# A change to a kernel

A Trainium2 kernel in Tile for eight cores. Each change is traced through the code before it is run; then its result is given, and at the end why.

## The inputs

From the reference program:

~~~python
kernel_name = 'mk_sandwich_d1_jaxref_r4_4ada02'
~~~

The reference program's inputs, by name, type and shape, before any split over the cores:

~~~text
L0_attn_x: bfloat16 [2, 2048, 256]
L0_attn_g: bfloat16 [1]
L0_attn_uv_w: bfloat16 [1152, 256]
L0_attn_gamma: bfloat16 [2, 128]
L0_attn_beta: bfloat16 [2, 128]
L0_attn_w_rel: bfloat16 [511]
L0_attn_o_w: bfloat16 [256, 512]
L0_attn_res_scale: bfloat16 [256]
L0_ffn_gate_weight: bfloat16 [32, 256]
L0_ffn_e_score_correction_bias: bfloat16 [32]
L0_ffn_experts_gate_up: bfloat16 [32, 256, 256]
L0_ffn_experts_down: bfloat16 [32, 256, 128]
L0_ffn_shared_gate_w: bfloat16 [256, 256]
L0_ffn_shared_up_w: bfloat16 [256, 256]
L0_ffn_shared_down_w: bfloat16 [256, 256]
~~~

## The kernel

This version passes the check below.

~~~python
import numpy as np
import ml_dtypes
from contextlib import ExitStack
from concourse import mybir, bass, masks
from concourse.libnrt import PhysicalAddress, get_dma_mask_from_physical, logical_to_physical_core_id
BF = mybir.dt.bfloat16
F = mybir.dt.float32
AF = mybir.ActivationFunctionType
OP = mybir.AluOpType
AX = mybir.AxisListType
L, D, E, S, NE, I, T = 2048, 256, 512, 128, 32, 128, 512
P = 128
NEG = -1e30
CT = ((0,), (1,), (2,), (3,))
CN = (128, 128, 128, 128)
def input_shard_spec():
    return {"L0_attn_x": ("core_a", ("core_b", "hbm"), None)}
def _rope_table():
    half = S // 2
    freq = (10000.0 ** (np.arange(half) / half)).astype(np.float32)
    pos = np.arange(L, dtype=np.float32)
    ang = (pos[:, None] * freq[None]).astype(np.float32).astype(np.float64)
    c, s = np.cos(ang), np.sin(ang)
    t = np.concatenate([c, s, -s], 1).reshape(4, 4, P, 192)
    tab = np.ascontiguousarray(t.transpose(0, 2, 1, 3)).reshape(4, P, 768)
    flat = np.ascontiguousarray(np.concatenate([c, s], 1).reshape(4, 512, 128).transpose(0, 2, 1))
    return tab.astype(ml_dtypes.bfloat16), flat.astype(ml_dtypes.bfloat16)
def _targets(arm):
    me = arm.logical % 4
    out = []
    for d in range(1, 4):
        dst = logical_to_physical_core_id(arm.logical - me + (me ^ d), arm.node_id_4, trn_type="TRN2")
        mask = get_dma_mask_from_physical(arm.pa.phys, dst)
        assert mask == 0xFFFF and dst // 8 == arm.pa.phys // 8
        out.append((dst, mask))
    return out
def kernel(tc, ins, outs):
    nc = tc.nc
    tab, flat = _rope_table()
    cs_d = nc.inline_tensor(tab, name="ropetab")
    cst_d = nc.inline_tensor(flat, name="ropeflat")
    flag_d = nc.inline_tensor(np.repeat(np.array([[0.0], [0.0], [0.0], [1.0]] * 2, dtype=np.float32), P, 1), name="qflag")
    rev_d = nc.dram_tensor("wext", [1024], BF)
    comb_d = [nc.dram_tensor("combd%d" % i, [NE, n], BF) for i, n in enumerate(CN)]
    xb = ins["L0_attn_x"][0]
    uvw = ins["L0_attn_uv_w"]
    def bcast1(ap, n):
        return ap.rearrange("(o a) -> o a", o=1).to_broadcast([P, n])
    with ExitStack() as es:
        cst = es.enter_context(tc.tile_pool(name="cst", bufs=1))
        work = es.enter_context(tc.tile_pool(name="work", bufs=2))
        work3 = es.enter_context(tc.tile_pool(name="work3", bufs=4))
        psA = es.enter_context(tc.tile_pool(name="psA", bufs=4, space=bass.MemoryType.PSUM))
        psB = es.enter_context(tc.tile_pool(name="psB", bufs=2, space=bass.MemoryType.PSUM))
        psC = es.enter_context(tc.tile_pool(name="psC", bufs=2, space=bass.MemoryType.PSUM))
        def bankA(dt=F):
            return psA.tile([P, 512 if dt == F else 1024], dt, name="bankA", tag="bankA")
        def bankB(dt=F):
            return psB.tile([P, 512 if dt == F else 1024], dt, name="bankB", tag="bankB")
        def bankC(dt=F):
            return psC.tile([P, 512 if dt == F else 1024], dt, name="bankC", tag="bankC")
        uvT = cst.tile([P, 2, 1152], BF, name="uvT")
        xo = cst.tile([P, 4, D], BF, name="xo")
        csq = cst.tile([P, 4, 192], BF, name="csq")
        csT = cst.tile([P, 512], BF, name="csT")
        ident = cst.tile([P, P], BF, name="ident")
        gb = cst.tile([P, 2, 2, S], BF, name="gb")
        gsc = cst.tile([P, 1], BF, name="gsc")
        w510 = cst.tile([P, 1], BF, name="w510")
        flg = cst.tile([P, 1], F, name="flg")
        rsc = cst.tile([P, D], BF, name="rsc")
        ebias = cst.tile([P, NE], BF, name="ebias")
        Tb = cst.tile([P, 896], BF, name="Tb")
        w4 = cst.tile([P, 4], BF, name="w4")
        xv = xb.rearrange("(t p) h -> p t h", p=P)
        nc.sync.dma_start(out=xo[:, 0:2, :], in_=xv[:, 0:2, :])
        nc.scalar.dma_start(out=xo[:, 2:4, :], in_=xv[:, 2:4, :])
        nc.sync.dma_start_transpose(out=uvT[:], in_=uvw[:, :])
        nc.gpsimd.dma_start(out=gsc[:], in_=bcast1(ins["L0_attn_g"][:], 1))
        nc.gpsimd.dma_start(out=gb[:, 0], in_=ins["L0_attn_gamma"][:, :].rearrange("(o a) s -> o a s", o=1).to_broadcast([P, 2, S]))
        nc.gpsimd.dma_start(out=gb[:, 1], in_=ins["L0_attn_beta"][:, :].rearrange("(o a) s -> o a s", o=1).to_broadcast([P, 2, S]))
        pid = nc.scalar.partition_id()
        quarter = nc.scalar.snap(pid % 4)
        nc.scalar.dma_start(out=csq[:], in_=cs_d[bass.ds(quarter, 1), :, :].rearrange("o p (t s) -> p (o t) s", t=4))
        nc.scalar.dma_start(out=csT[:], in_=cst_d[bass.ds(quarter, 1), :, :].rearrange("o p t -> p (o t)"))
        nc.scalar.dma_start(out=w510[:], in_=bcast1(ins["L0_attn_w_rel"][510:511], 1))
        nc.scalar.dma_start(out=flg[:], in_=flag_d[bass.ds(pid, 1), :].rearrange("o p -> p o"))
        owT = cst.tile([P, 4, D], BF, name="owT")
        gtT = cst.tile([P, 2, NE], BF, name="gtT")
        sgT = cst.tile([P, 2, 256], BF, name="sgT")
        suT = cst.tile([P, 2, 256], BF, name="suT")
        sdT = cst.tile([P, 2, 256], BF, name="sdT")
        guT = cst.tile([P, 2, 8192], BF, name="guT")
        dnT = cst.tile([P, 8192], BF, name="dnT")
        def late_loads():
            guf = ins["L0_ffn_experts_gate_up"][:, :, :].rearrange("e i h -> (e i) h")
            dnf = ins["L0_ffn_experts_down"][:, :, :].rearrange("e h i -> (e h) i")
            def gu(c):
                for b in range(c * 2048, (c + 1) * 2048, 1024 if c == 3 else 2048):
                    r = slice(b, b + (1024 if c == 3 else 2048))
                    nc.sync.dma_start_transpose(out=guT[:, :, r], in_=guf[r, :])
            def dn(c):
                r = slice(c * 2048, (c + 1) * 2048)
                nc.sync.dma_start_transpose(out=dnT[:, r].rearrange("p (o f) -> p o f", o=1), in_=dnf[r, :])
            nc.sync.dma_start_transpose(out=owT[:], in_=ins["L0_attn_o_w"][:, :])
            nc.sync.dma_start_transpose(out=gtT[:], in_=ins["L0_ffn_gate_weight"][:, :])
            gu(0)
            nc.sync.dma_start_transpose(out=sgT[:], in_=ins["L0_ffn_shared_gate_w"][:, :])
            nc.sync.dma_start_transpose(out=suT[:], in_=ins["L0_ffn_shared_up_w"][:, :])
            gu(1)
            gu(2)
            nc.sync.dma_start_transpose(out=sdT[:], in_=ins["L0_ffn_shared_down_w"][:, :])
            dn(0)
            gu(3)
            for c in range(1, 4):
                dn(c)
        mhalf = cst.tile([P, 8], F, name="mhalf")
        ones = cst.tile([P, P], BF, name="ones")
        nc.vector.memset(ones[:], 1.0)
        isq = float(1.0 / np.sqrt(np.float32(S)))
        bk = cst.tile([P, 1], F, name="bk")
        wf = cst.tile([P, 1], F, name="wf")
        cnt = [0]
        def small(n):
            cnt[0] += 1
            return cst.tile([P, n], F, name="sm%d" % cnt[0])
        def stats(srcs):
            n = len(srcs)
            cnt[0] += 1
            mv = cst.tile([P, n, 2], F, name="mv%d" % cnt[0])
            st = work.tile([P, n, 6], F, name="bnst%d" % n)
            for k, s in enumerate(srcs):
                nc.vector.bn_stats(st[:, k, :], s)
            for k in range(n):
                nc.vector.bn_aggr(mv[:, k, :], st[:, k, :])
            return mv
        def rms_scale(var, n):
            a, b, r = small(n), small(n), small(n)
            nc.vector.tensor_scalar(a[:], var, scalar1=1e-5, scalar2=1e-10, op0=OP.add, op1=OP.mult)
            nc.vector.tensor_tensor(a[:], a[:], var, op=OP.max)
            nc.gpsimd.tensor_tensor(b[:], a[:], mhalf[:, 0:n], op=OP.pow)
            nc.vector.tensor_scalar(r[:], b[:], scalar1=gsc[:, 0:1], scalar2=None, op0=OP.mult)
            return r
        def ln_scale(var, n):
            a, r = small(n), small(n)
            nc.gpsimd.tensor_scalar(a[:], var, scalar1=1e-5, scalar2=None, op0=OP.add)
            nc.gpsimd.tensor_tensor(r[:], a[:], mhalf[:, 0:n], op=OP.pow)
            return r
        def shift(mv, r, n):
            b = small(n)
            nc.vector.scalar_tensor_tensor(b[:], mv[:, :, 0], -1.0, r[:], op0=OP.mult, op1=OP.mult)
            return b
        def normed(out, src, r, b, k):
            nc.scalar.activation(out, src, AF.Identity, scale=r[:, k:k + 1], bias=b[:, k:k + 1])
        tabs = {}
        Bd = cst.tile([P, 2, 2, 64], BF, name="Bd")
        def rope_table(a):
            g_ = gb[:, 0, a:a + 1, :].to_broadcast([P, 4, S])
            gc, gs = (cst.tile([P, 4, S], BF, name="rope%s%d" % (x, a)) for x in "cs")
            nc.vector.tensor_tensor(gc[:].rearrange("p t (o s) -> p t o s", o=2), g_.rearrange("p t (o s) -> p t o s", o=2),
                                    csq[:, :, 0:64].rearrange("p t (o s) -> p t o s", o=1).to_broadcast([P, 4, 2, 64]), op=OP.mult)
            nc.vector.tensor_tensor(gs[:], g_, csq[:, :, 64:192], op=OP.mult)
            tabs[a] = gc, gs
        def beta_table():
            b4 = gb[:, 1].rearrange("p a (o s) -> p a o s", o=2)
            lo, hi = slice(0, 64), slice(64, 128)
            one = ident[lo, lo].rearrange("p (x o s) -> p x o s", x=1, o=1).to_broadcast([64, 2, 2, 64])
            nc.vector.tensor_tensor(Bd[lo], b4[lo], one, op=OP.mult)
            two = ident[hi, hi].rearrange("p (x s) -> p x s", x=1).to_broadcast([64, 2, 64])
            nc.vector.scalar_tensor_tensor(Bd[hi, :, 0, :], b4[hi, :, 1, :], -1.0, two, op0=OP.mult, op1=OP.mult)
            nc.vector.tensor_tensor(Bd[hi, :, 1, :], b4[hi, :, 0, :], two, op=OP.mult)
        def rope_mul(a, m):
            r = []
            for k, x in enumerate(tabs[a]):
                r.append(cst.tile([P, 4, S], BF, name="roped%d%d" % (a, k)))
                o, i, j = (y.rearrange("p t (o s) -> p t o s", o=2) for y in (r[k][:], m, x[:]))
                nc.vector.tensor_tensor(o[:, :, ::-1, :] if k else o, i, j, op=OP.mult)
            return r
        def rope_beta(a):
            acc = bankA()
            nc.tensor.matmul(acc[:], Bd[:, a].rearrange("p o s -> p (o s)"), csT[:], start=True, stop=False, skip_group_check=True)
            return acc
        def rope_sum(acc, r):
            for t in range(4):
                o = acc[:, t * P:(t + 1) * P]
                nc.tensor.matmul(o, r[0][:, t, :], ident[:], start=False, stop=False, skip_group_check=True)
            for t in range(4):
                o = acc[:, t * P:(t + 1) * P]
                nc.tensor.matmul(o, r[1][:, t, :], ident[:], start=False, stop=(t == 3), skip_group_check=True)
        kown = cst.tile([P, 512], BF, name="kown")
        krem = [cst.tile([P, 512], BF, name="krem%d" % d) for d in range(3)]
        vrem = [cst.tile([P, 4, 512], BF, name="vrem%d" % d, tag="vrem%d" % d) for d in range(3)]
        vown = cst.tile([P, 4, 512], BF, name="vown")
        xc = cst.tile([P, 4, D], BF, name="xc")
        xcT = cst.tile([P, 4, 2, P], BF, name="xcT")
        rsd = cst.tile([P, 4, P], BF, name="rsd")
        xnoT = cst.tile([P, 2, T], BF, name="xnoT")
        qT = cst.tile([P, T], BF, name="qT")
        uT = cst.tile([P, 4, T], BF, name="uT")
        mvo = cst.tile([P, 4, 2], F, name="mvo")
        class Own:
            def __init__(self, t0, n):
                self.t0, self.n, self.pv = t0, n, {}
            def centred(self):
                st = work.tile([P, self.n, 6], F, name="bno%d" % self.n)
                self.pt = [bankA(BF), bankA(BF)]
                for t in range(self.n):
                    nc.vector.bn_stats(st[:, t, :], xo[:, t, :])
                for t in range(self.n):
                    nc.vector.bn_aggr(mvo[:, t, :], st[:, t, :])
            def shifted(self, t):
                nc.vector.tensor_scalar(xc[:, t, :], xo[:, t, :], scalar1=mvo[:, t, 0:1], scalar2=None, op0=OP.subtract)
                for h in range(2):
                    nc.tensor.transpose(self.pt[t // 2][:, (2 * (t % 2) + h) * P:(2 * (t % 2) + h + 1) * P], xc[:, t, h * P:(h + 1) * P], ident)
            def lift(self, t, eng):
                (eng.copy if eng is nc.scalar else eng.tensor_copy)(xcT[:, t:t + 2, :, :].rearrange("p t h c -> p (t h c)"), self.pt[t // 2][:, 0:512])
            def scale(self):
                n = self.n
                mv = mvo[:, self.t0:self.t0 + n, :]
                a, b, r = small(n), small(n), small(n)
                self.r = r
                def last():
                    nc.vector.tensor_tensor(a[:], a[:], mv[:, :, 1], op=OP.max)
                    nc.gpsimd.tensor_tensor(b[:], a[:], mhalf[:, 0:n], op=OP.pow)
                    nc.gpsimd.tensor_scalar(r[:], b[:], scalar1=gsc[:, 0:1], scalar2=None, op0=OP.mult)
                nc.vector.tensor_scalar(a[:], mv[:, :, 1], scalar1=1e-10, scalar2=1e-15, op0=OP.mult, op1=OP.add)
                last()
            def flipx(self):
                for t in range(4):
                    nc.vector.tensor_scalar(rsd[:, t, :], ident[:], scalar1=self.r[:, t:t + 1], scalar2=None, op0=OP.mult)
                self.fx = [bankA(), bankB()]
                for h in range(2):
                    for t in range(4):
                        nc.tensor.matmul(self.fx[h][:, t * P:(t + 1) * P], xc[:, t, h * P:(h + 1) * P], rsd[:, t, :], start=True, stop=True)
            def liftx(self):
                nc.scalar.copy(xnoT[:, 0, :], self.fx[0][:])
                nc.vector.tensor_copy(xnoT[:, 1, :], self.fx[1][:])
            def base(self):
                pq = bankA()
                n = self.n
                for k in range(n):
                    for h in range(2):
                        nc.tensor.matmul(pq[:, k * P:(k + 1) * P], xcT[:, k, h, :], uvT[:, h, 1024:1152], start=(h == 0), stop=(h == 1))
                self.b = cst.tile([P, n, S], BF, name="base")
                for k in range(n):
                    nc.scalar.activation(self.b[:, k, :], pq[:, k * P:(k + 1) * P], AF.Silu, scale=self.r[:, k:k + 1])
            def vmul(self, t):
                pv = self.pv[t] = (bankB, bankB, bankC, bankA)[t]()
                for h in range(2):
                    nc.tensor.matmul(pv[:], xcT[:, t, h, :], uvT[:, h, 512:1024], start=(h == 0), stop=(h == 1))
            def vact(self, t):
                nc.scalar.activation(vown[:, t, :], self.pv[t][:], AF.Silu, scale=self.r[:, t:t + 1])
            def u(self, e):
                pu = bankB()
                for h in range(2):
                    nc.tensor.matmul(pu[:], uvT[:, h, e * P:(e + 1) * P], xnoT[:, h, :], start=(h == 0), stop=(h == 1))
                nc.scalar.activation(uT[:, e, :], pu[:], AF.Silu)
        xlr = cst.tile([P, 4, D], F, name="xlr")
        def residual(t0, n):
            lro = ln_scale(mvo[:, t0:t0 + n, 1], n)
            for k in range(n):
                t = t0 + k
                nc.gpsimd.tensor_scalar(xlr[:, t, :], xo[:, t, :], scalar1=mvo[:, t, 0:1], scalar2=lro[:, k:k + 1], op0=OP.subtract, op1=OP.mult)
                nc.gpsimd.tensor_tensor(xlr[:, t, :], xlr[:, t, :], rsc[:], op=OP.mult)
        class Attn:
            def __init__(self, ck):
                self.ck, self.n, self.i0 = ck, CN[ck], CT[ck][0] * P
                self.g = 512 // self.n
                self.units = (0, 1, 2, 3)
                self.av = None
                self.K = {}
            def scores(self, u):
                n, i0 = self.n, self.i0
                ps = bankC()
                b = self.units[u]
                for k in range(4):
                    o = ps[:, k * n:(k + 1) * n]
                    kk = krem[b - 1][:, k * P:(k + 1) * P] if b else kown[:, k * P:(k + 1) * P]
                    nc.tensor.matmul(o, kk, qT[:, i0:i0 + n], start=True, stop=(b != 3))
                    if b == 3:
                        hi = 511 - i0 + k * P
                        lo = hi - n
                        nc.tensor.matmul(o, ident[:], Td[:, hi:(lo if lo >= 0 else None):-1], start=False, stop=True)
                r = work3.tile([P, 512], BF, name="rr")
                nc.scalar.activation(r[:], ps[:], AF.Relu, scale=isq, bias=bk[:, 0:1])
                K = work3.tile([P, 512], BF, name="KK")
                nc.vector.tensor_tensor(K[:], r[:], r[:], op=OP.mult)
                self.K[u] = K
            def values(self, u):
                n = self.n
                if self.av is None:
                    self.av = [bankA() for _ in range(n // P)]
                s = self.units[u]
                for k in range(4):
                    vv = vrem[s - 1][:, k, :] if s else vown[:, k, :]
                    first = u == 0 and k == 0
                    last = u == len(self.units) - 1 and k == self.g - 1
                    for e in range(4):
                        b, o = (e * n) // 512, (e * n) % 512
                        nc.tensor.matmul(self.av[b][:, o:o + n], vv[:, e * P:(e + 1) * P], self.K[u][:, k * n:(k + 1) * n],
                                         start=(first and o == 0), stop=(last and o + n == 512), skip_group_check=True)
            def finish(self):
                n, i0 = self.n, self.i0
                uo = cst.tile([P, 4, n], BF, name="uo%d" % self.ck)
                m = 512 // n
                for b in range(len(self.av)):
                    nc.vector.tensor_tensor(uo[:, m * b:m * (b + 1), :], self.av[b][:].rearrange("p (a i) -> p a i", a=m), uT[:, m * b:m * (b + 1), i0:i0 + n], op=OP.mult)
                return uo
        x1 = cst.tile([P, 4, D], F, name="x1")
        late = {}
        gms, mks = [], []
        for ck in range(len(CT)):
            gms.append(cst.tile([P, 12], F, name="gm%d" % ck))
            mks.append(cst.tile([P, NE + 2], F, name="mk%d" % ck))
        ebh = cst.tile([P, NE], F, name="ebh")
        def post(ck, uo, res):
            ts_ = CT[ck]
            t0, nt, n = ts_[0], len(ts_), CN[ck]
            po = bankB()
            for k in range(nt):
                for e in range(4):
                    nc.tensor.matmul(po[:, k * D:(k + 1) * D], uo[:, e, k * P:(k + 1) * P], owT[:, e, :], start=(e == 0), stop=(e == 3))
            yield
            y = work.tile([P, nt, D], F, name="y%d" % nt, tag="y")
            nc.vector.tensor_tensor(y[:], po[:, 0:nt * D].rearrange("p (t h) -> p t h", t=nt), xlr[:, t0:t0 + nt, :], op=OP.add)
            if ck > 1:
                yield
            mv = stats([y[:, k, :] for k in range(nt)])
            ry = ln_scale(mv[:, :, 1], nt)
            z = work.tile([P, nt, D], F, name="z%d" % nt, tag="z")
            def scaled(o_, src, mv, r):
                nc.vector.tensor_scalar(o_, src, scalar1=mv[:, 0, 0:1], scalar2=r[:, 0:1], op0=OP.subtract, op1=OP.mult)
            yield
            if ck < 2:
                scaled(z[:, 0, :], y[:, 0, :], mv, ry)
            else:
                by = shift(mv, ry, nt)
                normed(z[:, 0, :], y[:, 0, :], ry, by, 0)
                yield
            (nc.gpsimd if ck > 1 else nc.vector).tensor_tensor(x1[:, t0:t0 + nt, :], z[:], xo[:, t0:t0 + nt, :], op=OP.add)
            yield
            mv = stats([x1[:, t, :] for t in ts_])
            rz = ln_scale(mv[:, :, 1], nt)
            x2 = work.tile([P, nt, D], F, name="x2%d" % nt, tag="x2")
            xh = work.tile([P, nt, D], BF, name="xh%d" % nt, tag="xh")
            xl = work.tile([P, nt, D], BF, name="xl%d" % nt, tag="xl")
            yield
            if ck < 2:
                for o_ in (xh, x2):
                    scaled(o_[:, 0, :], x1[:, t0, :], mv, rz)
            else:
                bz = shift(mv, rz, nt)
                for o_ in (xh, x2):
                    normed(o_[:, 0, :], x1[:, t0, :], rz, bz, 0)
                yield
            (nc.gpsimd if ck > 1 else nc.vector).tensor_tensor(xl[:], x2[:], xh[:], op=OP.subtract)
            xhT = cst.tile([P, 2, n], BF, name="xhT%d" % ck)
            xlT = cst.tile([P, 2, n], BF, name="xlT%d" % ck)
            res["x"] = xhT
            yield
            pt = bankB(BF)
            for q, src in ((0, xh), (1, xl)):
                for h in range(2):
                    for k in range(nt):
                        o = (2 * q + h) * n + k * P
                        nc.tensor.transpose(pt[:, o:o + P], src[:, k, h * P:(h + 1) * P], ident)
            nc.scalar.copy(xhT[:].rearrange("p h t -> p (h t)"), pt[:, 0:2 * n])
            nc.scalar.copy(xlT[:].rearrange("p h t -> p (h t)"), pt[:, 2 * n:4 * n])
            yield
            lg = bankB()
            for k in range(nt):
                m = 0
                for src in (xhT, xlT):
                    for h in range(2):
                        nc.tensor.matmul(lg[:, k * NE:(k + 1) * NE], src[:, h, k * P:(k + 1) * P], gtT[:, h, :], start=(m == 0), stop=(m == 3))
                        m += 1
            th = work.tile([P, NE], F, name="th")
            nc.scalar.activation(th[:], lg[:, 0:NE], AF.Tanh, scale=0.5)
            yield
            sfc = work.tile([P, NE], F, name="sfc")
            nc.vector.scalar_tensor_tensor(sfc[:], th[:], 0.5, ebh[:], op0=OP.mult, op1=OP.add)
            sco = work.tile([P, NE], F, name="sco")
            nc.vector.tensor_scalar(sco[:], th[:], scalar1=0.5, scalar2=0.5, op0=OP.mult, op1=OP.add)
            gm, mk = gms[ck], mks[ck]
            sf4 = sfc[:].rearrange("p (g k) -> p g k", k=4)
            nc.vector.tensor_reduce(gm[:, 0:8], sf4, axis=AX.X, op=OP.max)
            if ck:
                yield
            g8 = work.tile([P, 8], F, name="g8")
            nc.vector.max(g8[:], gm[:, 0:8])
            nc.vector.memset(g8[:, 4:8], NEG)
            gr = work.tile([P, 12], F, name="gr")
            nc.vector.match_replace(gr[:], g8[:], gm[:], 1e30)
            if ck:
                yield
            nc.vector.scalar_tensor_tensor(mk[:, 0:NE].rearrange("p (g k) -> p g k", k=4),
                                           gr[:, 0:8].rearrange("p (g o) -> p g o", o=1).to_broadcast([P, 8, 4]), 1e29, sf4, op0=OP.is_ge, op1=OP.mult)
            if not ck:
                yield
            e8 = work.tile([P, 8], F, name="e8")
            nc.vector.max(e8[:], mk[:, 0:NE])
            nc.vector.memset(e8[:, 6:8], NEG)
            if ck:
                yield
            er = work.tile([P, NE + 2], F, name="er")
            nc.vector.match_replace(er[:], e8[:], mk[:], 1e30)
            sm = work.tile([P, 1], F, name="sm")
            nc.vector.scalar_tensor_tensor(er[:, 0:NE], er[:, 0:NE], 1e29, sco[:], op0=OP.is_ge, op1=OP.mult, accum_out=sm[:])
            if ck:
                yield
            nc.vector.tensor_scalar(sm[:], sm[:], scalar1=1e-20, scalar2=0.4, op0=OP.add, op1=OP.mult)
            cb = work.tile([P, 1, NE], BF, name="cb")
            nc.vector.reciprocal(sm[:], sm[:])
            if ck:
                yield
            nc.vector.tensor_scalar(cb[:, 0, :], er[:, 0:NE], scalar1=sm[:, 0:1], scalar2=None, op0=OP.mult)
            yield
            pc = bankB(BF)
            for k in range(nt):
                nc.tensor.transpose(pc[0:NE, k * P:(k + 1) * P], cb[:, k, :], ident)
            combT = work.tile([NE, n], BF, name="combT%d" % nt, tag="combT")
            nc.vector.tensor_copy(combT[:], pc[0:NE, 0:n])
            q, cs_ = (nc.sync, 4) if ck else (nc.gpsimd, 2)
            q.dma_start(out=comb_d[ck][:, :], in_=combT[:])
            yield
            if ck < 2:
                Cb = cst.tile([P, NE, n], BF, name="Cb%d" % ck)
            else:
                if ck == 2:
                    late["Cb"] = cst.tile([P, 2, NE, n], BF, name="Cb23")
                Cb = late["Cb"][:, ck - 2]
            for c in range(cs_):
                r = slice(c * NE // cs_, (c + 1) * NE // cs_)
                q.dma_start(out=Cb[:, r, :], in_=comb_d[ck][r, :].rearrange("(o e) t -> o e t", o=1).to_broadcast([P, NE // cs_, n]))
            yield
            res["C"] = Cb
            yield
        LAG = 18
        hpool = es.enter_context(tc.tile_pool(name="hpool", bufs=LAG + 2))
        class Moe:
            NU = (NE + 2) // 2
            def __init__(self, ck, res, on_dve):
                self.ck, self.res, self.on_dve = ck, res, on_dve
                self.acc = None
                self.h, self.pend = {}, []
            def gateup(self, u):
                x = self.res["x"]
                pg = bankA()
                for which in range(2):
                    for k in range(2):
                        m = u * 2 + k
                        o = which * 256 + k * P
                        for h in range(2):
                            if m < 2:
                                w = (sgT, suT)[which][:, h, m * P:(m + 1) * P]
                            else:
                                w = guT[:, h, (m - 2) * 256 + which * P:(m - 2) * 256 + (which + 1) * P]
                            nc.tensor.matmul(pg[:, o:o + P], w, x[:, h, :], start=(h == 0), stop=(h == 1))
                sg = work3.tile([P, 256], BF, name="sg")
                nc.scalar.activation(sg[:], pg[:, 0:256], AF.Silu)
                hT = self.h[u] = hpool.tile([P, 256], BF, name="hT")
                def product():
                    nc.vector.tensor_tensor(hT[:], pg[:, 256:512], sg[:], op=OP.mult)
                    if u:
                        self.pend.append(u)
                return product
            def weigh(self):
                if "C" not in self.res:
                    return
                for u in self.pend[:2]:
                    eng = nc.vector if u in self.on_dve else nc.gpsimd
                    eng.tensor_tensor(self.h[u][:], self.h[u][:], self.res["C"][:, 2 * u - 2:2 * u, :].rearrange("p e t -> p (e t)"), op=OP.mult)
                self.pend = self.pend[2:]
            def down(self, u):
                assert u not in self.pend
                if self.acc is None:
                    self.acc = bankC()
                for k in range(2):
                    m = u * 2 + k
                    dw = sdT[:, m, :] if m < 2 else dnT[:, (m - 2) * 256:(m - 1) * 256]
                    nc.tensor.matmul(self.acc[:, 0:D], self.h[u][:, k * P:(k + 1) * P], dw, start=(m == 0), stop=(m == NE + 1))
        outf = outs[0][:, :, :].rearrange("b l h -> (b l) h")
        GT = ((0, 1), (2,), (3,))
        yos = [cst.tile([P, len(t), D], BF, name="yo%d" % i) for i, t in enumerate(GT)]
        def tail(ck, acc):
            ts_ = CT[ck]
            t0, nt = ts_[0], len(ts_)
            a3 = acc[:, 0:nt * D].rearrange("p (t h) -> p t h", t=nt)
            mv = stats([a3[:, k, :] for k in range(nt)])
            rf = ln_scale(mv[:, :, 1], nt)
            z = work.tile([P, nt, D], F, name="z%d" % nt, tag="z")
            for k in range(nt):
                nc.vector.tensor_scalar(z[:, k, :], a3[:, k, :], scalar1=mv[:, k, 0:1], scalar2=None, op0=OP.subtract)
            yield
            yo = yos[max(ck - 1, 0)][:, ck % 2 if ck < 2 else 0, :].rearrange("p (t h) -> p t h", t=1)
            for k in range(nt):
                nc.vector.scalar_tensor_tensor(yo[:, k, :], z[:, k, :], rf[:, k:k + 1], x1[:, t0 + k, :], op0=OP.mult, op1=OP.add)
            yield
        def gather(g):
            yo, nt, t0 = yos[g], len(GT[g]), GT[g][0]
            every = cst.tile([P, 8, nt * D], BF, name="every%d" % g, tag=("every0", "vrem0", "vrem2")[g])
            cuts = 4 if g == 2 else 1
            n = P // cuts
            parts = [slice(c * n, (c + 1) * n) for c in range(cuts)]
            with tc.collective(replica_groups=[list(range(8))], shared_outs=[every[:]], sems=cuts) as cc:
                incs = [cc.remote_dma_broadcast_einops(every[p_], yo[p_].rearrange("p t h -> p (t h)"), remote_sem=sem, repeat="R p f -> S p R f") for sem, p_ in zip(cc.sems, parts)]
                for sem, inc, p_ in zip(cc.sems, incs, parts):
                    cc.wait_inc(sem, inc, acquire=[every[p_]])
            for t in range(nt):
                for c, p_ in enumerate(parts):
                    (nc.scalar if c % 2 else nc.sync).dma_start(out=outf.rearrange("(r q) h -> q r h", r=8)[(t0 + t) * P + c * n:(t0 + t) * P + (c + 1) * n, :, :], in_=every[p_, :, t * D:(t + 1) * D])
        ET = mybir.EngineType
        A = [Attn(i) for i in range(4)]
        Td = cst.tile([P, 896], BF, name="Td")
        FRONT = {ET.PE, ET.Activation, ET.DVE, ET.Pool}
        oo = Own(0, 4)
        with tc.manual_schedule(engines=FRONT | {ET.SP}):
            table = cst.tile([P, 1], BF, name="table")
            nc.scalar.activation(table[:], ones[:, 0:1], AF.Silu)
            G, V = nc.gpsimd, nc.vector
            G.memset(mhalf[:], -0.5)
            masks.make_identity(nc, ident[:])
            nc.sync.dma_start(out=rev_d[0:511], in_=ins["L0_attn_w_rel"][:])
            nc.sync.dma_start(out=rsc[:], in_=bcast1(ins["L0_attn_res_scale"][:], D))
            nc.sync.dma_start(out=ebias[:], in_=bcast1(ins["L0_ffn_e_score_correction_bias"][:], NE))
            warm = bankC()
            def heat(n):
                for _ in range(n):
                    nc.tensor.matmul(warm[:, 0:P], ones[:], ones[:], start=True, stop=True)
            heat(37)
            oo.centred()
            oo.shifted(0)
            oo.shifted(1)
            oo.scale()
            G.tensor_copy(w4[:], w510[:, 0:1].to_broadcast([P, 4]))
            G.tensor_scalar(bk[:], w510[:], scalar1=isq, scalar2=None, op0=OP.mult)
            G.tensor_copy(wf[:], w510[:])
            nc.sync.dma_start(out=rev_d[511:1023].rearrange("(p a) -> p a", a=4), in_=w4[:])
            oo.shifted(2)
            oo.shifted(3)
            oo.lift(0, nc.vector)
            oo.lift(2, nc.vector)
            rope_table(1)
            beta_table()
            oo.base()
            for t in range(4):
                oo.vmul(t)
            oo.vact(0)
            oo.vact(1)
            oo.vact(2)
            kr = rope_mul(1, oo.b[:])
            ka = rope_beta(1)
            rope_sum(ka, kr)
            nc.scalar.copy(kown[:, :], ka[:])
            oo.vact(3)
            rope_table(0)
            qr = rope_mul(0, oo.b[:])
            qa = rope_beta(0)
            rope_sum(qa, qr)
            oo.flipx()
            V.tensor_copy(qT[:], qa[:])
            oo.liftx()
            SQ = [(A[k], u) for k, u in ((0, 0), (1, 0), (0, 1), (1, 1), (0, 2), (0, 3), (1, 2), (1, 3))] + [(a, u) for a in A[2:] for u in range(4)]
            A[0].scores(0)
            A[1].scores(0)
            oo.u(0)
            oo.u(1)
            nc.scalar.dma_start(out=Tb[:], in_=bass.AP(tensor=rev_d, offset=0, ap=[[1, P], [1, 896]]))
            past = cst.tile([1, 1], BF, name="past")
            G.tensor_copy(past[:], uvT[0:1, 0, 0:1])
            group = tc.collective(replica_groups=[list(range(8))], shared_outs=[t[:] for t in krem + vrem], sems=6)
            with group as cc:
                got, passed, sent = cc.sems[0:4], cc.sems[4], cc.sems[5]
                n_passed = cc.remote_sem_update_broadcast(passed).ins.remote_sem_inc()
                for arm in tc.SwitchCoreId([ET.Pool], n=512):
                    to = _targets(arm)
                    n_sent = [0]
                    def send(d, dst, src, slot=None):
                        core, mask = to[d]
                        pa = PhysicalAddress.from_phys(core)
                        cc.remote_dma(dst, src, remote_sem=got[d if slot is None else slot], local_sem=sent, pid=pa.pnc, routing_id=pa.rid, dma_engine_mask=mask)
                        n_sent[0] += 16
                    send(1, vrem[1][:, 0:2, :], vown[:, 0:2, :])
                    send(1, krem[1][:], kown[:, :])
                    send(0, krem[0][:], kown[:, :], 3)
                    send(0, vrem[0][:, 0:2, :], vown[:, 0:2, :])
                    send(1, vrem[1][:, 2:4, :], vown[:, 2:4, :])
                    send(0, vrem[0][:, 2:4, :], vown[:, 2:4, :])
                    cc.wait_inc(got[1], 48, acquire=[krem[1][:], vrem[1][:]], block_collective=True)
                    send(0, vrem[2][:], vrem[1][:], 2)
                    send(0, krem[2][:], krem[1][:], 2)
                cc.wait_inc(got[3], 16, acquire=[krem[0][:]])
                cc.wait_inc(got[0], 32, acquire=[vrem[0][:]])
                cc.wait_inc(got[2], 32, acquire=[krem[2][:], vrem[2][:]])
                cc.wait_inc(sent, n_sent[0], acquire_for_writing=[vown[:], kown[:], vrem[1][:], krem[1][:]])
                cc.wait_inc(passed, n_passed, acquire=[krem[2][:]])
            late_loads()
            residual(0, 2)
            for t_ in gms + mks:
                G.memset(t_[:], NEG)
            G.tensor_scalar(ebh[:], ebias[:], scalar1=0.5, scalar2=None, op0=OP.add)
            A[0].scores(1)
            A[0].values(0)
            V.tensor_scalar(Td[:], Tb[:], scalar1=wf[:, 0:1], scalar2=flg[:, 0:1], op0=OP.subtract, op1=OP.mult)
            oo.u(2)
            oo.u(3)
            A[1].scores(1)
            A[1].values(0)
            residual(2, 2)
        def adv(g, n=1):
            for _ in range(n):
                next(g, None)
        with tc.manual_schedule(engines=FRONT):
            R = [{} for _ in CT]
            G = [None] * 4
            before = {7: [0], 8: [0], 9: [0], 10: [0], 12: [0], 15: [1]}
            after = {11: [1, 0], 12: [0], 13: [1]}
            end = {6: [0], 11: [0], 14: [0]}
            for k in range(2, len(SQ)):
                a, u = SQ[k]
                for p_ in before.get(k, ()):
                    adv(G[p_])
                if k + 2 < len(SQ):
                    SQ[k + 2][0].scores(SQ[k + 2][1])
                for p_ in after.get(k, ()):
                    adv(G[p_])
                a.values(u)
                if u == 3:
                    G[a.ck] = post(a.ck, a.finish(), R[a.ck])
                for p_ in end.get(k, ()):
                    adv(G[p_])
            on_dve = (range(1, 17, 2), range(1, 17, 2),range(1,17,2), (0, 1, 2, 3, 5, 7, 9, 11, 12, 13, 14, 15, 16))
            moes = [Moe(ck, R[ck], on_dve[ck]) for ck in range(4)]
            NU = Moe.NU
            steps = {}
            for c, at in ((0, (5, 17)), (1, (1, 9, 12, 15, 19,20,21,22,23,24, 27, 27, 34)), (2, (2, 4, 6, 13, 14, 15, 18, 20, 22, 24, 27,28,29,30,31,32, 35,35,42)), (3, (25, 27,29, 30, 31, 32, 34, 36, 41, 43, 44,45,46,47,48,49, 51, 51, 58))):
                for g in at:
                    steps.setdefault(g, []).append(c)
            tails, gathers = {}, {53: 0, 66: 1}
            d = 0
            product = None
            for g in range(4 * NU + LAG):
                todo = product
                if g < 4 * NU:
                    product = moes[g // NU].gateup(g % NU)
                else:
                    product = None
                if todo:
                    todo()
                for p_ in steps.get(g, ()):
                    adv(G[p_])
                for m in moes:
                    m.weigh()
                if g in tails:
                    adv(tails[g])
                if g in gathers:
                    gather(gathers[g])
                while d < 4 * NU and d + max(6, LAG - max(0, d - 20) // 3) <= g:
                    moes[d // NU].down(d % NU)
                    d += 1
                    if d % NU == 0 and d < 4 * NU:
                        t = tail(d // NU - 1, moes[d // NU - 1].acc)
                        tails[g + 1] = tails[g + 5] = t
            t3 = tail(3, moes[3].acc)
            adv(t3, 3)
            gather(2)
~~~

## The check

Each version is built for the chip and then run in the instruction-level simulator with its race detector on. The run must end, and the outputs must be finite and agree with the reference within bounds. A version can fail by a data race, a semaphore race, a deadlock, NaN or inf, wrong values, a read of memory that it has not written, or a refusal by the build. The simulator fills memory that was never written with NaN and refuses most reads of bytes that still belong to an earlier tile. Tile gives a tile its slot at its first write; tiles of one tag take their slots in the order in which the code first writes them, while other ready work may be reordered; a deadlock over slots is found when the kernel is built.

## Change 1, to the kernel above

~~~diff
--- before.py
+++ after.py
@@ -83,8 +83,6 @@
         quarter = nc.scalar.snap(pid % 4)
         nc.scalar.dma_start(out=csq[:], in_=cs_d[bass.ds(quarter, 1), :, :].rearrange("o p (t s) -> p (o t) s", t=4))
         nc.scalar.dma_start(out=csT[:], in_=cst_d[bass.ds(quarter, 1), :, :].rearrange("o p t -> p (o t)"))
-        nc.scalar.dma_start(out=w510[:], in_=bcast1(ins["L0_attn_w_rel"][510:511], 1))
-        nc.scalar.dma_start(out=flg[:], in_=flag_d[bass.ds(pid, 1), :].rearrange("o p -> p o"))
         owT = cst.tile([P, 4, D], BF, name="owT")
         gtT = cst.tile([P, 2, NE], BF, name="gtT")
         sgT = cst.tile([P, 2, 256], BF, name="sgT")
@@ -154,21 +152,23 @@
             nc.scalar.activation(out, src, AF.Identity, scale=r[:, k:k + 1], bias=b[:, k:k + 1])
         tabs = {}
         Bd = cst.tile([P, 2, 2, 64], BF, name="Bd")
-        def rope_table(a):
+        def rope_table(a, k):
             g_ = gb[:, 0, a:a + 1, :].to_broadcast([P, 4, S])
-            gc, gs = (cst.tile([P, 4, S], BF, name="rope%s%d" % (x, a)) for x in "cs")
-            nc.vector.tensor_tensor(gc[:].rearrange("p t (o s) -> p t o s", o=2), g_.rearrange("p t (o s) -> p t o s", o=2),
-                                    csq[:, :, 0:64].rearrange("p t (o s) -> p t o s", o=1).to_broadcast([P, 4, 2, 64]), op=OP.mult)
-            nc.vector.tensor_tensor(gs[:], g_, csq[:, :, 64:192], op=OP.mult)
-            tabs[a] = gc, gs
+            x = cst.tile([P, 4, S], BF, name="rope%d%d" % (k, a))
+            tabs.setdefault(a, []).append(x)
+            if k:
+                nc.vector.tensor_tensor(x[:], g_, csq[:, :, 64:192], op=OP.mult)
+            else:
+                nc.vector.tensor_tensor(x[:].rearrange("p t (o s) -> p t o s", o=2), g_.rearrange("p t (o s) -> p t o s", o=2),
+                                        csq[:, :, 0:64].rearrange("p t (o s) -> p t o s", o=1).to_broadcast([P, 4, 2, 64]), op=OP.mult)
         def beta_table():
             b4 = gb[:, 1].rearrange("p a (o s) -> p a o s", o=2)
             lo, hi = slice(0, 64), slice(64, 128)
             one = ident[lo, lo].rearrange("p (x o s) -> p x o s", x=1, o=1).to_broadcast([64, 2, 2, 64])
-            nc.vector.tensor_tensor(Bd[lo], b4[lo], one, op=OP.mult)
+            nc.gpsimd.tensor_tensor(Bd[lo], b4[lo], one, op=OP.mult)
             two = ident[hi, hi].rearrange("p (x s) -> p x s", x=1).to_broadcast([64, 2, 64])
-            nc.vector.scalar_tensor_tensor(Bd[hi, :, 0, :], b4[hi, :, 1, :], -1.0, two, op0=OP.mult, op1=OP.mult)
-            nc.vector.tensor_tensor(Bd[hi, :, 1, :], b4[hi, :, 0, :], two, op=OP.mult)
+            nc.gpsimd.scalar_tensor_tensor(Bd[hi, :, 0, :], b4[hi, :, 1, :], -1.0, two, op0=OP.mult, op1=OP.mult)
+            nc.gpsimd.tensor_tensor(Bd[hi, :, 1, :], b4[hi, :, 0, :], two, op=OP.mult)
         def rope_mul(a, m):
             r = []
             for k, x in enumerate(tabs[a]):
@@ -176,17 +176,13 @@
                 o, i, j = (y.rearrange("p t (o s) -> p t o s", o=2) for y in (r[k][:], m, x[:]))
                 nc.vector.tensor_tensor(o[:, :, ::-1, :] if k else o, i, j, op=OP.mult)
             return r
-        def rope_beta(a):
+        def rope_sum(a, r):
             acc = bankA()
-            nc.tensor.matmul(acc[:], Bd[:, a].rearrange("p o s -> p (o s)"), csT[:], start=True, stop=False, skip_group_check=True)
+            for k in range(2):
+                for t in range(4):
+                    nc.tensor.matmul(acc[:, t * P:(t + 1) * P], r[k][:, t, :], ident[:], start=(k == 0 and t == 0), stop=False, skip_group_check=True)
+            nc.tensor.matmul(acc[:], Bd[:, a].rearrange("p o s -> p (o s)"), csT[:], start=False, stop=True, skip_group_check=True)
             return acc
-        def rope_sum(acc, r):
-            for t in range(4):
-                o = acc[:, t * P:(t + 1) * P]
-                nc.tensor.matmul(o, r[0][:, t, :], ident[:], start=False, stop=False, skip_group_check=True)
-            for t in range(4):
-                o = acc[:, t * P:(t + 1) * P]
-                nc.tensor.matmul(o, r[1][:, t, :], ident[:], start=False, stop=(t == 3), skip_group_check=True)
         kown = cst.tile([P, 512], BF, name="kown")
         krem = [cst.tile([P, 512], BF, name="krem%d" % d) for d in range(3)]
         vrem = [cst.tile([P, 4, 512], BF, name="vrem%d" % d, tag="vrem%d" % d) for d in range(3)]
@@ -219,12 +215,14 @@
                 mv = mvo[:, self.t0:self.t0 + n, :]
                 a, b, r = small(n), small(n), small(n)
                 self.r = r
-                def last():
-                    nc.vector.tensor_tensor(a[:], a[:], mv[:, :, 1], op=OP.max)
-                    nc.gpsimd.tensor_tensor(b[:], a[:], mhalf[:, 0:n], op=OP.pow)
-                    nc.gpsimd.tensor_scalar(r[:], b[:], scalar1=gsc[:, 0:1], scalar2=None, op0=OP.mult)
                 nc.vector.tensor_scalar(a[:], mv[:, :, 1], scalar1=1e-10, scalar2=1e-15, op0=OP.mult, op1=OP.add)
-                last()
+                nc.vector.tensor_tensor(a[:], a[:], mv[:, :, 1], op=OP.max)
+                self.pw = b
+                for q in (slice(0, 2), slice(2, 4)):
+                    nc.gpsimd.tensor_tensor(b[:, q], a[:, q], mhalf[:, 0:2], op=OP.pow)
+            def scaled(self, k):
+                q = slice(2 * k, 2 * k + 2)
+                nc.vector.tensor_scalar(self.r[:, q], self.pw[:, q], scalar1=gsc[:, 0:1], scalar2=None, op0=OP.mult)
             def flipx(self):
                 for t in range(4):
                     nc.vector.tensor_scalar(rsd[:, t, :], ident[:], scalar1=self.r[:, t:t + 1], scalar2=None, op0=OP.mult)
@@ -517,9 +515,11 @@
         with tc.manual_schedule(engines=FRONT | {ET.SP}):
             table = cst.tile([P, 1], BF, name="table")
             nc.scalar.activation(table[:], ones[:, 0:1], AF.Silu)
+            nc.scalar.dma_start(out=flg[:], in_=flag_d[bass.ds(pid, 1), :].rearrange("o p -> p o"))
             G, V = nc.gpsimd, nc.vector
             G.memset(mhalf[:], -0.5)
             masks.make_identity(nc, ident[:])
+            nc.sync.dma_start(out=w510[:], in_=bcast1(ins["L0_attn_w_rel"][510:511], 1))
             nc.sync.dma_start(out=rev_d[0:511], in_=ins["L0_attn_w_rel"][:])
             nc.sync.dma_start(out=rsc[:], in_=bcast1(ins["L0_attn_res_scale"][:], D))
             nc.sync.dma_start(out=ebias[:], in_=bcast1(ins["L0_ffn_e_score_correction_bias"][:], NE))
@@ -532,16 +532,20 @@
             oo.shifted(0)
             oo.shifted(1)
             oo.scale()
+            beta_table()
             G.tensor_copy(w4[:], w510[:, 0:1].to_broadcast([P, 4]))
             G.tensor_scalar(bk[:], w510[:], scalar1=isq, scalar2=None, op0=OP.mult)
             G.tensor_copy(wf[:], w510[:])
             nc.sync.dma_start(out=rev_d[511:1023].rearrange("(p a) -> p a", a=4), in_=w4[:])
             oo.shifted(2)
             oo.shifted(3)
-            oo.lift(0, nc.vector)
+            oo.lift(0, nc.scalar)
             oo.lift(2, nc.vector)
-            rope_table(1)
-            beta_table()
+            oo.scaled(0)
+            rope_table(1, 0)
+            oo.scaled(1)
+            rope_table(1, 1)
+            rope_table(0, 0)
             oo.base()
             for t in range(4):
                 oo.vmul(t)
@@ -549,14 +553,12 @@
             oo.vact(1)
             oo.vact(2)
             kr = rope_mul(1, oo.b[:])
-            ka = rope_beta(1)
-            rope_sum(ka, kr)
+            ka = rope_sum(1, kr)
             nc.scalar.copy(kown[:, :], ka[:])
             oo.vact(3)
-            rope_table(0)
+            rope_table(0, 1)
             qr = rope_mul(0, oo.b[:])
-            qa = rope_beta(0)
-            rope_sum(qa, qr)
+            qa = rope_sum(0, qr)
             oo.flipx()
             V.tensor_copy(qT[:], qa[:])
             oo.liftx()
~~~

### Trace

1. The diff, in order.
 - Hunk 1 removes the Activation-queue loads of `w510` and `flg` from before the manual block.
 - Hunk 2 makes `rope_table(a, k)` build one bf16 [P,4,128] tile per call and append it to `tabs[a]`. The three products of `beta_table` move from DVE to Pool.
 - Hunk 3 drops `rope_beta`. `rope_sum(a, r)` now takes its own `bankA`, issues eight 128-column matmuls, then the 512-column `Bd` by `csT` matmul.
 - Hunk 4 splits the Pool pow of `scale` into columns 0:2 and 2:4. The product with `gsc` moves to DVE in `scaled(k)`.
 - Hunks 5 to 7 put the `flg` load on Activation and the `w510` load on SP inside the manual block, reorder calls, and give `lift(0)` to Activation.

2. `w510`: who writes it before its readers? `nc.sync.dma_start(out=w510[:], in_=bcast1(...[510:511], 1))` is traced before `G.tensor_copy(w4[:], ...)`, `G.tensor_scalar(bk[:], ...)` and `G.tensor_copy(wf[:], ...)`. The DMA carries a Tile semaphore, so the Pool reads wait for landed data. On SP the order is `w510`, `rev_d[0:511]`, `rsc`, `ebias`, then `rev_d[511:1023]`, which waits on `w4`. The load stands ahead of the waiting store, so no cycle forms on SP. The broadcast source repeats one DRAM element, and the Trainium skill's DMA page allows a source to repeat.

3. `flg`: the only printed reader is `V.tensor_scalar(Td[:], ..., scalar2=flg[:, 0:1], ...)`, traced after the collective. The load comes after `table`, on the queue that computed `pid`. The shape is the same: one row of 128 fp32 into [P,1]. `table` depends only on the memset of `ones`, so Activation is not held by anything later. `pid` is produced on Activation before the block, and nothing printed rewrites it. Closed by `pid = nc.scalar.partition_id()`.

4. `rope_table` names: could two tiles share one slot in `cst` (bufs=1)? "rope%d%d" % (k, a) gives rope01 for (1,0), rope11 for (1,1), rope00 for (0,0) and rope10 for (0,1). The product tiles are "roped%d%d", so they are distinct. There are four tiles of 1024 bytes per partition as before, so there is no growth.

5. List order: `tabs[1]` receives k=0 then k=1 before `rope_mul(1, ...)`. `tabs[0]` receives k=0 early, and k=1 at `rope_table(0, 1)`, directly before `rope_mul(0, ...)`. `enumerate(tabs[a])` then reverses the halves only for index 1, which is the `csq[:, :, 64:192]` product (s, -s). The values match the old pair `gc, gs`.

6. `beta_table` on Pool: are the operands legal? `Bd`, `gb` and `ident` are all SBUF, so the ban on PSUM for this engine is not touched. Within each instruction both inputs and the output start at partition 0 (lo) or 64 (hi). The patterns have at most three free dims (x, o, s), as on DVE. Two of the three are `tensor_tensor`, which this kernel already runs on Pool. The other is `nc.gpsimd.scalar_tensor_tensor` with immediate -1.0; every earlier use of that op is on `nc.vector`. The Trainium skill does not say whether Pool takes it. The arithmetic is a plain two-op elementwise form, with ops that Pool already runs in its tensor-scalar form (subtract, mult). No printed line shows a refusal, so this stays as a residual risk of H.

7. Order around `beta_table`: `ident` comes from `masks.make_identity` before it, and `gb` from loads issued on the Pool queue before the block. On Pool the neighbours are the two pows in front and `w4` behind. The pows wait on the DVE max of `a`. That max follows `shifted(0)`, `shifted(1)` and the bn work, none of which waits on Pool except through `ident` for the transposes, made earlier. The Q7 non-barrier warning concerns reads of another core's partitions: each product reads and writes the same partitions, and Tile adds waits besides. The PE read of `Bd` comes in `rope_sum`, after all three writes.

8. `scale` and `scaled`: with n=4, `a` is written over 4 columns, `b` by pows at 0:2 and 2:4 with `mhalf[:, 0:2]`, and `r` by `scaled(0)` at 0:2 and `scaled(1)` at 2:4. Both come before `oo.base()`, whose first trip reads r[:,0:1] and last trip r[:,3:4]. No column stays NaN. `gsc` is a bf16 [P,1] pointer scalar on DVE beside fp32 data; the Trainium skill's VectorE page says such a scalar is read at its own dtype and converted. Could DVE stall? `scaled` waits for pow, and pow waits for a DVE instruction issued earlier, so no loop forms.

9. `lift(0, nc.scalar)`: `eng.copy` is chosen by the identity test. It reads `pt[0][:, 0:512]` bf16 from PSUM (1024 bytes of one bank), which ScalarE may read, and writes xcT[:,0:2], 2*2*128 = 512 elements. The transposes for t=0,1 fill offsets 0, 128, 256 and 384 of that bank. t=2,3 go to `pt[1]`, a different bank, so the Activation read and the later PE writes do not share one. `lift(2, nc.vector)` reads `pt[1]`. The writer/reader pairs are data dependencies, so Tile orders them.

10. PSUM slots of bankA (4): `pt` takes 0 and 1, `pq` 2, `vmul(3)` 3, `ka` waits for `pt[0]`, `qa` for `pt[1]`, `fx[0]` for `pq`. `ka` is freed from waiting by the Activation lift, which precedes base's Silus on that queue; `pt[1]` by a DVE lift that precedes `rope_mul`. `pq` is released by base's last Silu, also earlier than `flipx`. Moving `ka`'s first write behind `rope_mul` delays it but does not change the order of first writes. No cycle.

11. Accumulation in `rope_sum`. The first matmul, k=0 t=0, has `start=True` on columns 0:128. The Trainium skill's PSUM page says it clears the written bits of the whole 2 KiB bank on the quadrants written, here all four since M=128.
 - k=0, t=1..3: bits are clear at 128:256, 256:384 and 384:512, so each overwrites and sets its bits.
 - k=1, t=0..3: bits are set, so each adds.
 - Beta matmul, 512 columns: all bits set, so it adds everywhere.
 Does a later `start` wipe a partial sum? `start=(k == 0 and t == 0)` is true once, so no. All 512 columns are written before the add, so no NaN is accumulated. The sum has the same three terms in another fp32 order. `stop=True` sits on the final matmul, which covers the bank, with `skip_group_check=True` on all nine.

12. Consumers: `nc.scalar.copy(kown[:, :], ka[:])` and `V.tensor_copy(qT[:], qa[:])` follow the whole sum through the returned `acc`, and `ka = rope_sum(1, kr)` rebinds the name properly. No printed call to `rope_beta` or `last` remains. The sends read `kown` and `vown` through the unchanged collective.

13. Weighing. Every moved read has its writer under the same name, no slot cycle appears, and rounding changes only by fp32 addition order. The riskiest new PSUM access is the overwrite at t=1..3 with `start=False`, closed by the bank-wide clear of the single `start` at t=0. What remains is the Pool form of `scalar_tensor_tensor`, with no printed evidence against it. The forecast is a pass, with a build refusal as the leading alternative.

Verdict before the run: it passes the check (chance of passing: 84 in 100).

### Result

The version was refused by the build.

~~~text
ValueError: I-258: Engine Pool is invalid for TensorScalarPtr instruction. Must be DVE. A scalar_tensor_tensor runs only on the Vector engine (DVE), and the compiler refuses the program. Use nc.vector.scalar_tensor_tensor
~~~

## Trying a fix

Step 6 raised this risk. I-258 refuses Pool for TensorScalarPtr, which is `nc.gpsimd.scalar_tensor_tensor(Bd[hi, :, 0, :], ...)`, moved by hunk 2. As a `scalar_tensor_tensor`, that one product must return to DVE; the two `tensor_tensor` products can stay on Pool. Every other printed `scalar_tensor_tensor` is already on `nc.vector`.

~~~diff
--- before.py
+++ after.py
@@ -168,5 +168,5 @@
             nc.gpsimd.tensor_tensor(Bd[lo], b4[lo], one, op=OP.mult)
             two = ident[hi, hi].rearrange("p (x s) -> p x s", x=1).to_broadcast([64, 2, 64])
-            nc.gpsimd.scalar_tensor_tensor(Bd[hi, :, 0, :], b4[hi, :, 1, :], -1.0, two, op0=OP.mult, op1=OP.mult)
+            nc.vector.scalar_tensor_tensor(Bd[hi, :, 0, :], b4[hi, :, 1, :], -1.0, two, op0=OP.mult, op1=OP.mult)
             nc.gpsimd.tensor_tensor(Bd[hi, :, 1, :], b4[hi, :, 0, :], two, op=OP.mult)
         def rope_mul(a, m):
~~~

The refused form then runs on DVE with the operands it had in the passing kernel; both SBUF inputs start at partition 64. It waits only for `gb` and `ident`, and at most for earlier Pool work whose own DVE inputs were issued before it, so no cycle forms. Two engines now fill `Bd`, on disjoint bytes. A second fault hidden by the early refusal, in the Pool products or the reordered front, is the remaining risk. Chance of passing: 87 in 100.

The patched version passed the check.

The run confirms that the build accepts the program once this product is on DVE, and that the moved loads, the Pool products and the reordered front then pass together; the patched version was not run on a chip. The patch cures the fault. It takes back one of the three products that the change moved to Pool: that product is issued on DVE again, now between the DVE instructions of `oo.scale()` and `oo.shifted(2)`.

## Why change 1 failed

The rule that decides the case comes from the message: the engine alone is at fault, and operands, values and ordering play no part. Before the change, every `scalar_tensor_tensor` of the kernel stood on `nc.vector`, so the rule was kept. The refused version yields no program.

The trace in hindsight. Step 6 went wrong. It quoted `nc.gpsimd.scalar_tensor_tensor` and noted that "every earlier use of that op is on `nc.vector`". It then argued legality from "ops that Pool already runs in its tensor-scalar form", assuming that one instruction form on an engine vouches for another. Step 13 kept this as the leading alternative but forecast a pass.

The code offered a strong hint rather than proof. The kernel before the change calls `scalar_tensor_tensor` in `shift`, `post`, `tail` and the old `beta_table`, always on `nc.vector`. Meanwhile `tensor_scalar`, `tensor_tensor`, `tensor_copy` and `memset` do appear on Pool. Knowing that this op is DVE-only, which here the message states, would have settled it.

Step 7 also rests part of its case on "each product reads and writes the same partitions". The Q7 cores are counted from an operand's start partition, so a product that starts at 64 need not use the core that served those partitions in an instruction that starts at 0. The refusal did not turn on this.

The run of the patched version showed no other fault. The bank-wide clear of step 11 and the slot order of step 10 stand in the patched version too, whose patch leaves those lines alone.

To carry over. When a change moves instructions from DVE to Pool, check each instruction form for that engine by itself: `scalar_tensor_tensor` is refused there, although this kernel runs `tensor_tensor` and `tensor_scalar` with `mult` on Pool and the build accepts them.
